# Flamingo block: gated time-decay context mixing, then gated SiLU feed-forward

A Trainium2 kernel in raw Bass, and a series of changes to it. Each change is traced through the code, then its result is given.

The kernel works through eight chunks of 512 tokens in nine runs: chunk 0 as two half runs, then one full run for each other chunk, most of them in a hardware loop. While `ffn` of one run passes through sixteen slots, the normalisation and scan work of the next run is issued in steps spread over the same slots, with run 2's starting already in slot 12 of run 0. Weights arrive in twelve pieces that are split into an fp16 high part and a bf16 low part; the four `w2` pieces first pass through a Hadamard transform, partly matmuls into `po` and partly butterfly stages of `sums` and `differences`. The raw pieces and the butterfly buffers `fw` alias memory that later holds activations and late weights. Each engine runs its own instruction list, and only counting semaphores order the engines, with `wait_split` turning a piece number into counts of `raw_lo_vector` and `raw_lo_pool`.

## The inputs

The reference program's inputs, by name, type and shape:

~~~text
x: float32 [16, 256, 512]
ctx_2048: float32 [16, 256, 512]
g_xattn: float32 [1]
g_ffn: float32 [1]
L0_xattn_time_decay: float32 [512]
L0_xattn_time_first: float32 [512]
L0_ffn_W1: float32 [2048, 512]
L0_ffn_W2: float32 [512, 2048]
L0_ffn_W3: float32 [2048, 512]
~~~

## The kernel

This version passes the check below.

~~~python
from contextlib import ExitStack
import numpy as np
import concourse.bass as bass
from concourse import mybir
F32 = mybir.dt.float32
F16 = mybir.dt.float16
BF16 = mybir.dt.bfloat16
I32 = mybir.dt.int32
ALU = mybir.AluOpType
ACT = mybir.ActivationFunctionType
P = 128
B, T, D, H = 16, 256, 512, 2048
TOK = 512
NB = TOK // T
CHUNKS = B * T // TOK
RUNS = CHUNKS + 1
KT = D // P
SLOTS = H // P
LAG = 2
HBUF = 4
EPS = 1e-5
F16_MAX = 65504.0
RSQRT_MAGIC = float(0x5F3759DF)
NEWTON = 3
LN_STEPS = 2 + 3 * NEWTON
WP = 4
PW = H // WP
FLYS = (3, 3, 3, 3)
STAT_STEP = [(0, 1), (2, 0), (11, 1), (13, 0)]
FRONT1_END = 11
SPLIT_SLOT = {0: 6, 2: 7, 4: 8, 6: 9, 8: 10, 10: 11}
LO_ON_VECTOR = (2, 3, 4, 5, 7, 9, 11)
def flamingo_block(nc, x_in, v_in, tdf_in, gx_in, gf_in, w1_in, w3_in, w2_in, had_in, out):
    with ExitStack() as ctx:
        def sb(name, shape, dt):
            return ctx.enter_context(nc.sbuf_tensor(name, shape, dt))
        def ps(name, shape):
            return ctx.enter_context(nc.psum_tensor(name, shape, F32))
        def sem(name):
            return ctx.enter_context(nc.semaphore(name))
        w1h, w1l = sb("w1h", [P, WP, KT, PW], F16), sb("w1l", [P, WP, KT, PW], BF16)
        w3h, w3l = sb("w3h", [P, WP, KT, PW], F16), sb("w3l", [P, WP, KT, PW], BF16)
        w2h, w2l = sb("w2h", [P, KT, SLOTS, P], F16), sb("w2l", [P, KT, SLOTS, P], BF16)
        xin = sb("xin", [P, KT, TOK], F32)
        v = sb("v", [P, KT, TOK], F32)
        x1 = sb("x1", [P, 2, KT, TOK], F32)
        xc = sb("xc", [P, KT, TOK], F32)
        ea = sb("ea", [P, KT, TOK], F32)
        eb = sb("eb", [P, KT, TOK], F32)
        bv = sb("bv", [P, KT, TOK], F32)
        psum2 = sb("psum2", [P, 2, TOK], F32)
        var_eps = sb("var_eps", [P, TOK], F32)
        rstd = sb("rstd", [P, TOK], F32)
        newton_tmp = sb("newton_tmp", [P, TOK], F32)
        xn = sb("xn", [P, 2, KT * TOK], F32)
        xnh = [xn[:, par, 0:KT * TOK // 2].bitcast(F16).rearrange("p (k n) -> p k n", k=KT)
               for par in range(2)]
        xnl = [xn[:, par, KT * TOK // 2:].bitcast(BF16).rearrange("p (k n) -> p k n", k=KT)
               for par in range(2)]
        work = sb("work", [P, 9 * TOK], F32)
        th = work[:, 0:2 * TOK].rearrange("p (b n) -> p b n", b=2)
        hf = work[:, 2 * TOK:4 * TOK].rearrange("p (b n) -> p b n", b=2)
        hh = work[:, 4 * TOK:6 * TOK].bitcast(F16).rearrange("p (b n) -> p b n", b=HBUF)
        hl = work[:, 6 * TOK:8 * TOK].bitcast(BF16).rearrange("p (b n) -> p b n", b=HBUF)
        ug = work[:, 8 * TOK:9 * TOK]
        had = sb("hadamard", [P, 2, P], F32)
        ones = sb("ones", [P, P], F32)
        cc = sb("cc", [P, 6, KT], F32)
        td, tf, exp_td, decay, bias_a, bias_b = (cc[:, i, :] for i in range(6))
        gt = sb("gt", [P, 4], F32)
        def last_pieces(w):
            return w[:, WP // 2:, :, :].rearrange("p a k n -> p (a k n)").bitcast(F32)
        raw = [x1[:, 1, :, :].rearrange("p k n -> p (k n)"), xn[:, 1, :],
               work[:, 0:4 * TOK], work[:, 4 * TOK:8 * TOK]]
        fw = [(last_pieces(w3h), last_pieces(w3l)), (last_pieces(w1h), last_pieces(w1l))]
        po = ps("po", [P, KT, TOK])
        pg = ps("pg", [P, TOK])
        pl = ps("pl", [P, TOK])
        pst = ps("pst", [P, 2, TOK])
        x_half, v_half = ([sem(f"{name}_half{h}") for h in range(2)] for name in "xv")
        x_loaded, v_loaded = sem("x_loaded"), sem("v_loaded")
        const_loaded, had_loaded = sem("const_loaded"), sem("had_loaded")
        raw_loaded = [sem(f"raw_loaded{i}") for i in range(4)]
        out_stored = [sem("out_stored0"), sem("out_stored1")]
        ones_set, biases = sem("ones_set"), sem("biases")
        cst_exp, cst_tanh, cst_decay = sem("cst_exp"), sem("cst_tanh"), sem("cst_decay")
        had_mm = sem("had_mm")
        had_read = sem("had_read")
        fly_add, fly_sub = sem("fly_add"), sem("fly_sub")
        raw_hi, raw_clamped = sem("raw_hi"), sem("raw_clamped")
        raw_lo_vector, raw_lo_pool = sem("raw_lo_vector"), sem("raw_lo_pool")
        pair_sum, chan_sum = sem("pair_sum"), sem("chan_sum")
        stat = sem("stat")
        centred, squared, normed = sem("centred"), sem("squared"), sem("normed")
        newton = sem("newton")
        exp_a, exp_b = sem("exp_a"), sem("exp_b")
        weighed = sem("weighed")
        scan_b, scan_a = sem("scan_b"), sem("scan_a")
        num_done, den_done = sem("num_done"), sem("den_done")
        rec_done, y_done, x1_done = sem("rec_done"), sem("y_done"), sem("x1_done")
        xn_hi, xn_lo = sem("xn_hi"), sem("xn_lo")
        gate, lin, down = sem("gate"), sem("lin"), sem("down")
        tanhed, gated, hidden = sem("tanhed"), sem("gated"), sem("hidden")
        hid_hi, hid_lo = sem("hid_hi"), sem("hid_lo")
        final = sem("final")
        down_tail, tail_stored = sem("down_tail"), sem("tail_stored")
        def wait(eng, s, count):
            if not isinstance(count, int) or count > 0:
                eng.wait_ge(s, count)
        class Run:
            def __init__(self, r, par=0, turn=0):
                self.r, self.par, self.turn = r, par, turn
                self.half = isinstance(r, int) and r < 2
                self.cols = slice(r * T, r * T + T) if self.half else slice(0, TOK)
                self.n = T if self.half else TOK
                self.batches = (r,) if self.half else range(NB)
            def previous(self):
                return Run(0) if self.half else Run(self.r - 1, 1 - self.par)
            def tile(self, j):
                return self.r * SLOTS + (j + 1)
            def downs(self, j):
                if self.half and self.r == 0:
                    return j + 1
                return self.r * SLOTS + (j + 1 - LAG)
            def nth(self, k, of):
                return self.r * of + (k + 1)
        def run_loop(eng, body, last=RUNS - 1):
            with eng.Fori(0, (last - 2) // 2) as i:
                for k in range(2):
                    body(Run(i * 2 + (2 + k), 1 - k, i))
        def front_steps(run, j):
            if not run.half:
                ahead = Run(run.r + 1, 1 - run.par, run.turn)
                return [(ahead, j)]
            at, start, end = run.r * SLOTS + j, FRONT1_END + 1, 2 * SLOTS - 1
            return ([(Run(1), e) for e in range(SLOTS) if e * FRONT1_END // (SLOTS - 1) == at] +
                    [(Run(2, 1), e) for e in range(SLOTS)
                     if start + e * (end - start) // (SLOTS - 1) == at])
        pieces = [("w1", 0), ("w3", 0)] + [("w2", q) for q in range(KT)]
        pieces += [(w, p) for p in range(1, WP) for w in ("w1", "w3")]
        W2_0, LATE = 2, 2 + KT
        place = [2, 3] + [0, 1] * (len(pieces) // 2 - 1)
        loads = [place[:n + 1].count(place[n]) for n in range(len(pieces))]
        parts = {"w1": (w1h, w1l), "w3": (w3h, w3l), "w2": (w2h, w2l)}
        def wait_split(eng, n):
            on_vector = sum(m < n for m in LO_ON_VECTOR)
            wait(eng, raw_lo_vector, on_vector)
            wait(eng, raw_lo_pool, n - on_vector)
        def hi_of(n):
            return parts[pieces[n][0]][0][:, pieces[n][1], :, :].rearrange("p a b -> p (a b)")
        def lo_of(n):
            return parts[pieces[n][0]][1][:, pieces[n][1], :, :].rearrange("p a b -> p (a b)")
        def split_source(n):
            q = n - W2_0
            return fw[q % 2][FLYS[q] % 2] if pieces[n][0] == "w2" else raw[place[n]]
        def weights_lo(eng, n, done):
            eng.wait_ge(raw_clamped, n + 1)
            eng.tensor_tensor(lo_of(n), split_source(n), hi_of(n), ALU.subtract).then_inc(done, 1)
        def butterfly(eng, q, stage, op, half, done):
            if stage == 0:
                eng.wait_ge(had_read, KT * q + KT)
                if q >= 2:
                    wait_split(eng, W2_0 + q - 1)
            else:
                eng.wait_ge(fly_add, sum(FLYS[:q]) + stage)
                eng.wait_ge(fly_sub, sum(FLYS[:q]) + stage)
            src, dst = (fw[q % 2][(stage + i) % 2] for i in range(2))
            inner = P << (FLYS[q] - 1 - stage)
            a = src.rearrange("p (o h i) -> p o h i", h=2, i=inner)
            b = dst.rearrange("p (o h i) -> p o h i", h=2, i=inner)
            eng.tensor_tensor(b[:, :, half, :], a[:, :, 0, :], a[:, :, 1, :], op).then_inc(done, 1)
        block = ctx.enter_context(nc.Block())
        @block.sync
        def _(sp):
            raw_in = {"w1": w1_in, "w3": w3_in, "w2": w2_in}
            def load_weights(n):
                if W2_0 + 2 <= n < LATE + 2:
                    sp.wait_ge(had_mm, KT * (n - W2_0 - 1))
                elif n >= LATE + 2:
                    wait_split(sp, n - 1)
                w, p = pieces[n]
                sp.dma_start(raw[place[n]], raw_in[w][p]).then_inc(raw_loaded[place[n]], 16)
            def load_half(dst, src, half, loaded):
                cols = slice(half * T, half * T + T)
                sp.dma_start(dst[:, :, cols], src[0][:, :, cols]).then_inc(loaded[half], 16)
            def load(c):
                sp.wait_ge(x1_done, c * KT + KT)
                sp.dma_start(xin[:, :, :], x_in[c]).then_inc(x_loaded, 16)
                sp.wait_ge(num_done, c * KT + KT)
                sp.dma_start(v[:, :, :], v_in[c]).then_inc(v_loaded, 16)
            def store(c, par):
                sp.wait_ge(final, c * KT + KT)
                sp.dma_start(out[c], x1[:, par, :, :]).then_inc(out_stored[par], 16)
            def steady(run):
                store(run.r - 2, 1 - run.par)
                load(run.r + 1)
            load_half(xin, x_in, 0, x_half)
            load_weights(0)
            sp.dma_start(cc[:, 0:2, :], tdf_in).then_inc(const_loaded, 16)
            sp.dma_start(gt[:, 0:1], gx_in.partition_broadcast(P)).then_inc(const_loaded, 16)
            sp.dma_start(gt[:, 1:2], gf_in.partition_broadcast(P)).then_inc(const_loaded, 16)
            sp.dma_start(had[:, :, :], had_in).then_inc(had_loaded, 16)
            load_weights(W2_0)
            load_weights(1)
            load_half(v, v_in, 0, v_half)
            load_weights(W2_0 + 1)
            load_half(xin, x_in, 1, x_half)
            load_half(v, v_in, 1, v_half)
            for n in range(W2_0 + 2, LATE):
                load_weights(n)
            for n in range(LATE, len(pieces)):
                load_weights(n)
            load(1)
            load(2)
            run_loop(sp, steady, last=RUNS - 3)
            steady(Run(RUNS - 3, 1))
            store(CHUNKS - 3, 1)
            store(CHUNKS - 2, 0)
            for d in range(KT):
                sp.wait_ge(final, CHUNKS * KT - KT + d + 1)
                sp.dma_start(out[CHUNKS - 1][:, d, :], x1[:, 1, d, :]).then_inc(tail_stored, 16)
            sp.wait_ge(out_stored[0], 16 * (CHUNKS // 2))
            sp.wait_ge(out_stored[1], 16 * (CHUNKS // 2 - 1))
            sp.wait_ge(tail_stored, 16 * KT)
        @block.tensor
        def _(pe):
            def statistic(run, k):
                bank = pst[:, k % 2, run.cols]
                if run.half:
                    if k == 0:
                        pe.wait_ge(x_half[run.r], 16)
                    elif k == 2:
                        pe.wait_ge(x1_done, run.nth(KT - 1, KT))
                    else:
                        pe.wait_ge(squared, run.nth(k // 2, 2))
                    src = (xin, eb, x1[:, 0, :, :], eb)[k][:, :, run.cols]
                    for t in range(KT):
                        mm = pe.matmul(bank, ones[:, :], src[:, t, :], start=(t == 0),
                                       stop=(t == KT - 1))
                    mm.then_inc(stat, 1)
                else:
                    pe.wait_ge(chan_sum, run.nth(k, 4) - 8)
                    if k % 2 == 0:
                        pe.wait_ge(centred, run.nth(k // 2, 2) - 1)
                    pe.matmul(bank, ones[:, :], psum2[:, 0, :], start=True, stop=True).then_inc(stat, 1)
            def hadamard(q):
                bits = KT - 1 if FLYS[q] == 2 else KT // 2
                n = W2_0 + q
                pe.wait_ge(raw_loaded[place[n]], 16 * loads[n])
                for g in range(KT):
                    wait(pe, had_read, KT * (q - 1) + g + 1)
                    sources = [s for s in range(KT) if (s ^ g) & ~bits == 0]
                    for s in sources:
                        negated = bin(g & s & bits).count("1") % 2
                        mm = pe.matmul(po[:, g, :], had[:, negated, :],
                                       raw[place[n]][:, s * TOK:(s + 1) * TOK],
                                       start=(s == sources[0]), stop=(s == sources[-1]))
                    mm.then_inc(had_mm, 1)
            def up(run, j, wh, wl, bank, freed, done):
                wait(pe, freed, run.tile(j - 1))
                piece, col = j // (PW // P), j % (PW // P) * P
                for k in range(KT):
                    hi, lo = wh[:, piece, k, col:col + P], wl[:, piece, k, col:col + P]
                    nh, nl = xnh[run.par][:, k, run.cols], xnl[run.par][:, k, run.cols]
                    pe.matmul(bank[:, 0:run.n], hi, nh, start=(k == 0), stop=False)
                    pe.matmul(bank[:, 0:run.n], hi, nl, start=False, stop=False)
                    mm = pe.matmul(bank[:, 0:run.n], lo, nh, start=False, stop=(k == KT - 1))
                mm.then_inc(done, 1)
            def down_tile(run, j, d):
                b, first = j % HBUF, j == 0 and not (run.half and run.r == 1)
                acc, h, l = po[:, d, run.cols], hh[:, b, run.cols], hl[:, b, run.cols]
                pe.matmul(acc, w2h[:, d, j, :], h, start=first, stop=False, skip_group_check=True)
                pe.matmul(acc, w2h[:, d, j, :], l, start=False, stop=False, skip_group_check=True)
                return pe.matmul(acc, w2l[:, d, j, :], h, start=False, stop=(j == SLOTS - 1),
                                 skip_group_check=True)
            def down_product(run, j):
                pe.wait_ge(hid_hi, run.tile(j))
                pe.wait_ge(hid_lo, run.tile(j))
                for d in range(KT):
                    if j == 0 and not run.half:
                        pe.wait_ge(final, run.nth(d, KT) - 2 * KT)
                    mm = down_tile(run, j, d)
                mm.then_inc(down, 1)
            def ffn(run, front=True):
                pe.wait_ge(xn_hi, run.nth(0, 1))
                pe.wait_ge(xn_lo, run.nth(0, 1))
                for j in range(SLOTS):
                    steps = front_steps(run, j) if front else []
                    if run.half and run.r == 0:
                        if j % (PW // P) == 0:
                            wait_split(pe, LATE + 2 * (j * P // PW) if j else W2_0)
                        if j == LAG:
                            wait_split(pe, LATE)
                    up(run, j, w1h, w1l, pg, gated, gate)
                    for ahead, step in steps:
                        if (step, 0) in STAT_STEP:
                            statistic(ahead, STAT_STEP.index((step, 0)))
                    up(run, j, w3h, w3l, pl, hidden, lin)
                    for ahead, step in steps:
                        if (step, 1) in STAT_STEP:
                            statistic(ahead, STAT_STEP.index((step, 1)))
                    if j >= LAG:
                        down_product(run, j - LAG)
                    elif not run.half:
                        down_product(run.previous(), SLOTS - LAG + j)
            pe.wait_ge(ones_set, 1)
            statistic(Run(0), 0)
            statistic(Run(0), 1)
            pe.wait_ge(had_loaded, 16)
            hadamard(0)
            hadamard(1)
            hadamard(2)
            statistic(Run(0), 2)
            statistic(Run(0), 3)
            hadamard(3)
            ffn(Run(0))
            ffn(Run(1))
            run_loop(pe, ffn)
            last = Run(RUNS - 1, 1)
            ffn(last, front=False)
            for d in range(KT):
                for j in range(SLOTS - LAG, SLOTS):
                    pe.wait_ge(hid_hi, last.tile(j))
                    pe.wait_ge(hid_lo, last.tile(j))
                    mm = down_tile(last, j, d)
                mm.then_inc(down_tail, 1)
        @block.scalar
        def _(act):
            def squares(run, k):
                act.wait_ge(centred, run.nth(k, 2))
                act.activation(eb[:, :, run.cols], xc[:, :, run.cols], ACT.Square).then_inc(squared, 1)
            def exps(run, e, bias, done):
                act.wait_ge(normed, run.nth(0, 2))
                for k in range(KT):
                    act.activation(e[:, k, run.cols], xc[:, k, run.cols], ACT.Exp,
                                   bias=bias[:, k:k + 1]).then_inc(done, 1)
            def norm_hi(run):
                act.wait_ge(normed, run.nth(1, 2))
                if not run.half:
                    act.wait_ge(lin, run.tile(-1) - SLOTS)
                act.copy(xnh[run.par][:, :, run.cols], xc[:, :, run.cols]).then_inc(xn_hi, 1)
            def tanh(run, j):
                act.wait_ge(gate, run.tile(j))
                wait(act, gated, run.tile(j - 2))
                act.activation(th[:, j % 2, 0:run.n], pg[:, 0:run.n], ACT.Tanh,
                               scale=0.5).then_inc(tanhed, 1)
            def weights_hi(n):
                if pieces[n][0] == "w2":
                    flown = sum(FLYS[:n - W2_0 + 1])
                    act.wait_ge(fly_add, flown)
                    act.wait_ge(fly_sub, flown)
                else:
                    act.wait_ge(raw_loaded[place[n]], 16 * loads[n])
                if n == LATE + 2:
                    wait_split(act, LATE)
                act.copy(hi_of(n), split_source(n)).then_inc(raw_hi, 1)
            def read_hadamard(q):
                if q >= 2:
                    act.wait_ge(fly_add, sum(FLYS[:q - 1]))
                    act.wait_ge(fly_sub, sum(FLYS[:q - 1]))
                    if FLYS[q - 2] % 2 == 0:
                        wait_split(act, W2_0 + q - 1)
                for g in range(KT):
                    act.wait_ge(had_mm, KT * q + g + 1)
                    act.mul(fw[q % 2][0][:, g * TOK:(g + 1) * TOK], po[:, g, :],
                            float(0.5 / np.sqrt(H))).then_inc(had_read, 1)
            def front_step(run, step):
                if step == 0:
                    squares(run, 0)
                elif step == 3:
                    exps(run, ea, bias_a, exp_a)
                    exps(run, eb, bias_b, exp_b)
                elif step == 11:
                    squares(run, 1)
                elif step == 14:
                    norm_hi(run)
            def ffn(run, front=True):
                for j in range(SLOTS):
                    tanh(run, j)
                    if run.half and run.r == 0 and j in SPLIT_SLOT:
                        weights_hi(SPLIT_SLOT[j])
                    for ahead, step in front_steps(run, j) if front else []:
                        front_step(ahead, step)
            act.wait_ge(const_loaded, 48)
            act.activation(exp_td, td, ACT.Exp).then_inc(cst_exp, 1)
            act.activation(gt[:, 2:4], gt[:, 0:2], ACT.Tanh).then_inc(cst_tanh, 1)
            act.wait_ge(cst_exp, 1)
            act.activation(decay, exp_td, ACT.Exp, scale=-1.0).then_inc(cst_decay, 1)
            act.wait_ge(biases, 2)
            weights_hi(0)
            squares(Run(0), 0)
            weights_hi(1)
            read_hadamard(0)
            exps(Run(0), eb, bias_b, exp_b)
            exps(Run(0), ea, bias_a, exp_a)
            read_hadamard(1)
            weights_hi(2)
            read_hadamard(2)
            squares(Run(0), 1)
            weights_hi(3)
            read_hadamard(3)
            norm_hi(Run(0))
            weights_hi(4)
            weights_hi(5)
            ffn(Run(0))
            ffn(Run(1))
            run_loop(act, ffn)
            ffn(Run(RUNS - 1, 1), front=False)
        @block.vector
        def _(dve):
            def centre(run, k):
                dve.wait_ge(stat, run.nth(2 * k, 4))
                if k == 0:
                    wait(dve, xn_hi, run.r)
                    wait(dve, xn_lo, run.r)
                else:
                    dve.wait_ge(x1_done, run.nth(KT - 1, KT))
                src = (xin if k == 0 else x1[:, run.par, :, :])[:, :, run.cols]
                mean = pst[:, 0:1, run.cols].to_broadcast([P, KT, run.n])
                dve.tensor_tensor(xc[:, :, run.cols], src, mean, ALU.subtract).then_inc(centred, 1)
            def rsqrt(run, k):
                base = run.r * (2 * LN_STEPS)
                at = k * LN_STEPS
                ve, rs, nt = (buf[:, 0:run.n] for buf in (var_eps, rstd, newton_tmp))
                dve.wait_ge(stat, run.nth(2 * k + 1, 4))
                dve.tensor_scalar(ve, pst[:, 1, run.cols], EPS, None, ALU.add).then_inc(newton, 1)
                dve.wait_ge(newton, base + (at + 1))
                dve.tensor_scalar(rs.bitcast(I32), ve.bitcast(I32), -0.5, RSQRT_MAGIC,
                                  ALU.mult, ALU.add).then_inc(newton, 1)
                for s in range(NEWTON):
                    step = at + 2 + 3 * s
                    dve.wait_ge(newton, base + step)
                    dve.tensor_tensor(nt, rs, rs, ALU.mult).then_inc(newton, 1)
                    dve.wait_ge(newton, base + (step + 1))
                    dve.scalar_tensor_tensor(out=nt, in0=nt, scalar=-0.5, in1=ve,
                                             op0=ALU.mult, op1=ALU.mult).then_inc(newton, 1)
                    dve.wait_ge(newton, base + (step + 2))
                    dve.scalar_tensor_tensor(out=rs, in0=nt, scalar=1.5, in1=rs,
                                             op0=ALU.add, op1=ALU.mult).then_inc(newton, 1)
            def normalise(run, k):
                dve.wait_ge(newton, run.nth(k, 2) * LN_STEPS)
                dve.wait_ge(squared, run.nth(k, 2))
                scale = rstd[:, 0:run.n].unsqueeze(1).to_broadcast([P, KT, run.n])
                dve.tensor_tensor(xc[:, :, run.cols], xc[:, :, run.cols], scale,
                                  ALU.mult).then_inc(normed, 1)
            def weigh(run):
                if run.half:
                    dve.wait_ge(v_half[run.r], 16)
                else:
                    dve.wait_ge(v_loaded, run.r * 16 - 16)
                cols = run.cols
                dve.wait_ge(exp_b, run.nth(KT - 1, KT))
                dve.tensor_tensor(bv[:, :, cols], eb[:, :, cols], v[:, :, cols],
                                  ALU.mult).then_inc(weighed, 1)
                dve.wait_ge(exp_a, run.nth(KT - 1, KT))
                dve.tensor_tensor(v[:, :, cols], ea[:, :, cols], v[:, :, cols],
                                  ALU.mult).then_inc(weighed, 1)
            def scan(run, buf, done):
                dve.wait_ge(weighed, run.nth(1, 2))
                for k in range(KT):
                    for b in run.batches:
                        seq = buf[:, k, b * T:(b + 1) * T]
                        last = dve.tensor_tensor_scan(seq, decay[:, k:k + 1].to_broadcast([P, T]), seq,
                                                      0.0, ALU.mult, ALU.add)
                    last.then_inc(done, 1)
            def reciprocal(run, k):
                dve.wait_ge(den_done, run.nth(k, KT))
                dve.reciprocal(eb[:, k, run.cols], eb[:, k, run.cols]).then_inc(rec_done, 1)
            def residual(run, k):
                dve.wait_ge(y_done, run.nth(k, KT))
                if k == 0 and not run.half:
                    wait_split(dve, len(pieces))
                dve.scalar_tensor_tensor(out=x1[:, run.par, k, run.cols], in0=bv[:, k, run.cols],
                                         scalar=gt[:, 2:3], in1=xin[:, k, run.cols], op0=ALU.mult,
                                         op1=ALU.add).then_inc(x1_done, 1)
            def norm_lo(run):
                dve.wait_ge(xn_hi, run.nth(0, 1))
                dve.tensor_tensor(xnl[run.par][:, :, run.cols], xc[:, :, run.cols],
                                  xnh[run.par][:, :, run.cols], ALU.subtract).then_inc(xn_lo, 1)
            def gate_times(run, j):
                wait(dve, hidden, run.tile(j - 1))
                dve.wait_ge(tanhed, run.tile(j))
                dve.scalar_tensor_tensor(out=ug[:, 0:run.n], in0=th[:, j % 2, 0:run.n], scalar=1.0,
                                         in1=pg[:, 0:run.n], op0=ALU.add,
                                         op1=ALU.mult).then_inc(gated, 1)
            def times_lin(run, j):
                dve.wait_ge(lin, run.tile(j))
                dve.wait_ge(gated, run.tile(j))
                wait(dve, hid_lo, run.tile(j - 2))
                dve.tensor_tensor(hf[:, j % 2, run.cols], ug[:, 0:run.n], pl[:, 0:run.n],
                                  ALU.mult).then_inc(hidden, 1)
            def hidden_hi(run, j):
                if not run.half or j >= HBUF:
                    dve.wait_ge(down, run.downs(j - HBUF))
                dve.wait_ge(hidden, run.tile(j))
                dve.tensor_scalar(hh[:, j % HBUF, run.cols], hf[:, j % 2, run.cols], F16_MAX, -F16_MAX,
                                  ALU.min, ALU.max).then_inc(hid_hi, 1)
            def finish(c, par, d, done, count):
                dve.wait_ge(done, count)
                dve.scalar_tensor_tensor(out=x1[:, par, d, :], in0=po[:, d, :], scalar=gt[:, 3:4],
                                         in1=x1[:, par, d, :], op0=ALU.mult,
                                         op1=ALU.add).then_inc(final, 1)
            def clamp(n):
                dve.wait_ge(raw_hi, n + 1)
                dve.tensor_scalar(hi_of(n), hi_of(n), F16_MAX, -F16_MAX, ALU.min,
                                  ALU.max).then_inc(raw_clamped, 1)
            def sums(q, stage):
                butterfly(dve, q, stage, ALU.add, 0, fly_add)
            def front_step_early(run, step):
                if step == 3:
                    normalise(run, 0)
                if 7 <= step <= 10:
                    reciprocal(run, step - 7)
                if step == 14:
                    normalise(run, 1)
            def front_step_late(run, step):
                if step == 0:
                    centre(run, 0)
                elif step == 2:
                    rsqrt(run, 0)
                elif step == 4:
                    weigh(run)
                elif step == 5:
                    scan(run, ea, scan_b)
                elif step == 6:
                    scan(run, v, scan_a)
                    if not isinstance(run.r, int):
                        dve.wait_ge(out_stored[run.par], run.turn * 16 + 16)
                elif 7 <= step <= 10:
                    residual(run, step - 7)
                elif step == 11:
                    centre(run, 1)
                elif step == 13:
                    rsqrt(run, 1)
                elif step == 14:
                    norm_lo(run)
            def ffn(run, front=True):
                for j in range(SLOTS):
                    steps = front_steps(run, j) if front else []
                    if j == LAG and not run.half:
                        for d in range(KT):
                            finish(run.r - 2, 1 - run.par, d, down, run.downs(-1))
                    gate_times(run, j)
                    if j > 0:
                        hidden_hi(run, j - 1)
                    elif not run.half or run.r > 0:
                        hidden_hi(run.previous(), SLOTS - 1)
                    if run.half and run.r == 0 and j in SPLIT_SLOT:
                        clamp(SPLIT_SLOT[j])
                    for ahead, step in steps[:1]:
                        front_step_early(ahead, step)
                    times_lin(run, j)
                    for ahead, step in steps[:1]:
                        front_step_late(ahead, step)
                    for ahead, step in steps[1:]:
                        front_step_early(ahead, step)
                        front_step_late(ahead, step)
                    if run.half and run.r == 0 and SPLIT_SLOT.get(j) in LO_ON_VECTOR:
                        weights_lo(dve, SPLIT_SLOT[j], raw_lo_vector)
            dve.memset(ones[:, :], 1.0 / D).then_inc(ones_set, 1)
            dve.wait_ge(const_loaded, 48)
            dve.tensor_scalar(bias_a, tf, -1.0, 0.0, ALU.mult, ALU.min).then_inc(biases, 1)
            dve.tensor_scalar(bias_b, tf, 0.0, None, ALU.min).then_inc(biases, 1)
            dve.wait_ge(cst_tanh, 1)
            dve.wait_ge(cst_decay, 1)
            a = Run(0)
            centre(a, 0)
            clamp(0)
            rsqrt(a, 0)
            normalise(a, 0)
            clamp(1)
            sums(0, 0)
            weigh(a)
            scan(a, ea, scan_b)
            scan(a, v, scan_a)
            sums(0, 1)
            sums(0, 2)
            for k in range(KT):
                reciprocal(a, k)
            sums(1, 0)
            clamp(2)
            weights_lo(dve, 2, raw_lo_vector)
            for k in range(KT):
                residual(a, k)
            centre(a, 1)
            sums(1, 1)
            sums(1, 2)
            rsqrt(a, 1)
            normalise(a, 1)
            clamp(3)
            norm_lo(a)
            weights_lo(dve, 3, raw_lo_vector)
            for stage in range(FLYS[2]):
                sums(2, stage)
            clamp(4)
            weights_lo(dve, 4, raw_lo_vector)
            for stage in range(FLYS[3]):
                sums(3, stage)
            clamp(5)
            weights_lo(dve, 5, raw_lo_vector)
            ffn(a)
            ffn(Run(1))
            run_loop(dve, ffn)
            last = Run(RUNS - 1, 1)
            ffn(last, front=False)
            hidden_hi(last, SLOTS - 1)
            for d in range(KT):
                finish(CHUNKS - 1, 1, d, down_tail, d + 1)
        @block.gpsimd
        def _(pool):
            def channel_sum(run, k):
                if k == 0:
                    pool.wait_ge(x_loaded, run.r * 16 - 16)
                elif k == 2:
                    pool.wait_ge(x1_done, run.nth(KT - 1, KT))
                else:
                    pool.wait_ge(squared, run.nth(k // 2, 2))
                pool.wait_ge(stat, run.nth(k, 4) - 1)
                src = (xin[:, :, :], eb[:, :, :], x1[:, run.par, :, :], eb[:, :, :])[k]
                pool.tensor_tensor(psum2[:, :, :], src[:, 0:2, :], src[:, 2:4, :],
                                   ALU.add).then_inc(pair_sum, 1)
                pool.wait_ge(pair_sum, run.nth(k, 4) - 8)
                pool.tensor_tensor(psum2[:, 0, :], psum2[:, 0, :], psum2[:, 1, :],
                                   ALU.add).then_inc(chan_sum, 1)
            def add_state(run, k, term, state, scanned, done):
                pool.wait_ge(scanned, run.nth(k, KT))
                t = term[:, k, run.cols].rearrange("p (b t) -> p b t", t=T)
                s = state[:, k, run.cols].rearrange("p (b t) -> p b t", t=T)
                pool.tensor_tensor(t[:, :, 1:T], t[:, :, 1:T], s[:, :, 0:T - 1], ALU.add)
                pool.tensor_tensor(t[:, :, 0:1], t[:, :, 0:1], s[:, :, 0:1],
                                   ALU.add).then_inc(done, 1)
            def quotient(run, k):
                pool.wait_ge(rec_done, run.nth(k, KT))
                pool.wait_ge(num_done, run.nth(k, KT))
                pool.tensor_tensor(bv[:, k, run.cols], bv[:, k, run.cols], eb[:, k, run.cols],
                                   ALU.mult).then_inc(y_done, 1)
            def hidden_lo(run, j):
                if not run.half or j >= HBUF:
                    pool.wait_ge(down, run.downs(j - HBUF))
                pool.wait_ge(hid_hi, run.tile(j))
                pool.tensor_tensor(hl[:, j % HBUF, run.cols], hf[:, j % 2, run.cols],
                                   hh[:, j % HBUF, run.cols], ALU.subtract).then_inc(hid_lo, 1)
            def differences(q, stage):
                butterfly(pool, q, stage, ALU.subtract, 1, fly_sub)
            def front_step(run, step):
                if step == 0 and not run.half:
                    channel_sum(run, 0)
                elif step == 1 and not run.half:
                    channel_sum(run, 1)
                elif step == 6:
                    for k in range(KT):
                        add_state(run, k, eb, ea, scan_b, den_done)
                elif step == 7:
                    for k in range(KT):
                        add_state(run, k, bv, v, scan_a, num_done)
                    quotient(run, 0)
                elif 8 <= step <= 10:
                    quotient(run, step - 7)
                    if step == 10 and not run.half:
                        channel_sum(run, 2)
                elif step == 12 and not run.half:
                    channel_sum(run, 3)
            def ffn(run, front=True):
                for j in range(SLOTS):
                    for ahead, step in front_steps(run, j) if front else []:
                        front_step(ahead, step)
                    if run.half and run.r == 0 and j in SPLIT_SLOT and SPLIT_SLOT[j] not in LO_ON_VECTOR:
                        weights_lo(pool, SPLIT_SLOT[j], raw_lo_pool)
                    if j > 0:
                        hidden_lo(run, j - 1)
                    elif not run.half or run.r > 0:
                        hidden_lo(run.previous(), SLOTS - 1)
            a = Run(0)
            weights_lo(pool, 0, raw_lo_pool)
            weights_lo(pool, 1, raw_lo_pool)
            differences(0, 0)
            for k in range(KT):
                add_state(a, k, eb, ea, scan_b, den_done)
            for k in range(KT):
                add_state(a, k, bv, v, scan_a, num_done)
            differences(0, 1)
            differences(0, 2)
            for k in range(KT):
                quotient(a, k)
            for q in range(1, KT):
                for stage in range(FLYS[q]):
                    differences(q, stage)
            ffn(a)
            ffn(Run(1))
            run_loop(pool, ffn)
            last = Run(RUNS - 1, 1)
            ffn(last, front=False)
            hidden_lo(last, SLOTS - 1)
def kernel(x, ctx_2048, g_xattn, g_ffn, L0_xattn_time_decay, L0_xattn_time_first,
           L0_ffn_W1, L0_ffn_W2, L0_ffn_W3):
    import concourse.bacc as bacc
    from concourse.bass_utils import run_bass_kernel_spmd
    def chunked(a):
        return np.ascontiguousarray(
            np.asarray(a).reshape(CHUNKS, TOK, KT, P).transpose(0, 3, 2, 1))
    def up_layout(w):
        return np.ascontiguousarray(
            np.asarray(w).reshape(WP, PW, KT, P).transpose(0, 3, 2, 1).reshape(WP, P, KT * PW))
    w2 = np.asarray(L0_ffn_W2).reshape(KT, P, SLOTS, P).transpose(0, 3, 2, 1).reshape(KT, P, SLOTS * P)
    per_channel = np.stack([np.asarray(L0_xattn_time_decay).reshape(KT, P).T,
                            np.asarray(L0_xattn_time_first).reshape(KT, P).T], axis=1)
    had = np.ones((1, 1), np.float32)
    while had.shape[0] < P:
        had = np.block([[had, had], [had, -had]])
    arrays = {
        "x_t": chunked(x), "ctx_t": chunked(ctx_2048), "tdf": np.ascontiguousarray(per_channel),
        "gx": np.asarray(g_xattn), "gf": np.asarray(g_ffn),
        "w1_t": up_layout(L0_ffn_W1), "w3_t": up_layout(L0_ffn_W3), "w2_t": np.ascontiguousarray(w2),
        "had_in": np.ascontiguousarray(np.stack([had, -had], axis=1)),
    }
    nc = bacc.Bacc("TRN2", target_bir_lowering=False, num_devices=1)
    args = [nc.dram_tensor(name, a.shape, F32, kind="ExternalInput").ap() for name, a in arrays.items()]
    out = nc.dram_tensor("out_t", (CHUNKS, P, KT, TOK), F32, kind="ExternalOutput").ap()
    flamingo_block(nc, *args, out)
    got = run_bass_kernel_spmd(nc, [arrays], core_ids=[0]).results[0]["out_t"]
    return np.asarray(got).transpose(0, 3, 2, 1).reshape(B, T, D)
~~~

## The check

Each version is built for the chip and then run in the instruction-level simulator with its race detector on. The run must end, and the outputs must be finite and agree with the reference within bounds. A version can fail by a data race (a PSUM bank conflict among them), a semaphore race, a deadlock, NaN or inf, wrong values, a read of memory that it has not written, or a refusal by the build. The simulator fills memory that was never written with NaN and refuses most reads of bytes that still belong to an earlier tile.

## Change 1, to the kernel above

~~~diff
--- before.py
+++ after.py
@@ -25,11 +25,11 @@
 LN_STEPS = 2 + 3 * NEWTON
 WP = 4
 PW = H // WP
-FLYS = (3, 3, 3, 3)
+FLYS = (3, 2, 2, 3)
 STAT_STEP = [(0, 1), (2, 0), (11, 1), (13, 0)]
 FRONT1_END = 11
-SPLIT_SLOT = {0: 6, 2: 7, 4: 8, 6: 9, 8: 10, 10: 11}
-LO_ON_VECTOR = (2, 3, 4, 5, 7, 9, 11)
+SPLIT_SLOT = {1: 6, 2: 7, 4: 8, 6: 9, 8: 10, 10: 11}
+LO_ON_VECTOR = (2, 3, 4, 5)
 def flamingo_block(nc, x_in, v_in, tdf_in, gx_in, gf_in, w1_in, w3_in, w2_in, had_in, out):
     with ExitStack() as ctx:
         def sb(name, shape, dt):
@@ -243,11 +243,11 @@
                     if k % 2 == 0:
                         pe.wait_ge(centred, run.nth(k // 2, 2) - 1)
                     pe.matmul(bank, ones[:, :], psum2[:, 0, :], start=True, stop=True).then_inc(stat, 1)
-            def hadamard(q):
+            def hadamard(q, g):
                 bits = KT - 1 if FLYS[q] == 2 else KT // 2
                 n = W2_0 + q
                 pe.wait_ge(raw_loaded[place[n]], 16 * loads[n])
-                for g in range(KT):
+                if True:
                     wait(pe, had_read, KT * (q - 1) + g + 1)
                     sources = [s for s in range(KT) if (s ^ g) & ~bits == 0]
                     for s in sources:
@@ -307,12 +307,17 @@
             statistic(Run(0), 0)
             statistic(Run(0), 1)
             pe.wait_ge(had_loaded, 16)
-            hadamard(0)
-            hadamard(1)
-            hadamard(2)
+            for q in range(2):
+                for g in range(KT):
+                    hadamard(q, g)
+            hadamard(2, 0)
             statistic(Run(0), 2)
+            hadamard(2, 1)
             statistic(Run(0), 3)
-            hadamard(3)
+            hadamard(2, 2)
+            hadamard(2, 3)
+            for g in range(KT):
+                hadamard(3, g)
             ffn(Run(0))
             ffn(Run(1))
             run_loop(pe, ffn)
@@ -377,8 +382,11 @@
             def ffn(run, front=True):
                 for j in range(SLOTS):
                     tanh(run, j)
-                    if run.half and run.r == 0 and j in SPLIT_SLOT:
-                        weights_hi(SPLIT_SLOT[j])
+                    if run.half and run.r == 0:
+                        if j == 0:
+                            weights_hi(LATE - 1)
+                        if j in SPLIT_SLOT:
+                            weights_hi(SPLIT_SLOT[j])
                     for ahead, step in front_steps(run, j) if front else []:
                         front_step(ahead, step)
             act.wait_ge(const_loaded, 48)
@@ -394,14 +402,13 @@
             exps(Run(0), eb, bias_b, exp_b)
             exps(Run(0), ea, bias_a, exp_a)
             read_hadamard(1)
+            squares(Run(0), 1)
             weights_hi(2)
             read_hadamard(2)
-            squares(Run(0), 1)
+            norm_hi(Run(0))
             weights_hi(3)
+            weights_hi(4)
             read_hadamard(3)
-            norm_hi(Run(0))
-            weights_hi(4)
-            weights_hi(5)
             ffn(Run(0))
             ffn(Run(1))
             run_loop(act, ffn)
@@ -550,6 +557,11 @@
                     for ahead, step in steps[:1]:
                         front_step_early(ahead, step)
                     times_lin(run, j)
+                    if run.half and run.r == 0 and j == 0:
+                        for stage in range(FLYS[-1]):
+                            sums(KT - 1, stage)
+                        clamp(LATE - 1)
+                        weights_lo(dve, LATE - 1, raw_lo_vector)
                     for ahead, step in steps[:1]:
                         front_step_late(ahead, step)
                     for ahead, step in steps[1:]:
@@ -573,31 +585,26 @@
             weigh(a)
             scan(a, ea, scan_b)
             scan(a, v, scan_a)
-            sums(0, 1)
-            sums(0, 2)
             for k in range(KT):
                 reciprocal(a, k)
-            sums(1, 0)
-            clamp(2)
-            weights_lo(dve, 2, raw_lo_vector)
+            sums(0, 1)
             for k in range(KT):
                 residual(a, k)
+            sums(0, 2)
             centre(a, 1)
+            sums(1, 0)
             sums(1, 1)
-            sums(1, 2)
             rsqrt(a, 1)
             normalise(a, 1)
+            clamp(2)
+            norm_lo(a)
+            weights_lo(dve, 2, raw_lo_vector)
+            sums(2, 0)
             clamp(3)
-            norm_lo(a)
             weights_lo(dve, 3, raw_lo_vector)
-            for stage in range(FLYS[2]):
-                sums(2, stage)
+            sums(2, 1)
             clamp(4)
             weights_lo(dve, 4, raw_lo_vector)
-            for stage in range(FLYS[3]):
-                sums(3, stage)
-            clamp(5)
-            weights_lo(dve, 5, raw_lo_vector)
             ffn(a)
             ffn(Run(1))
             run_loop(dve, ffn)
@@ -662,6 +669,9 @@
                     channel_sum(run, 3)
             def ffn(run, front=True):
                 for j in range(SLOTS):
+                    if run.half and run.r == 0 and j == 0:
+                        for stage in range(FLYS[-1]):
+                            differences(KT - 1, stage)
                     for ahead, step in front_steps(run, j) if front else []:
                         front_step(ahead, step)
                     if run.half and run.r == 0 and j in SPLIT_SLOT and SPLIT_SLOT[j] not in LO_ON_VECTOR:
@@ -678,11 +688,11 @@
                 add_state(a, k, eb, ea, scan_b, den_done)
             for k in range(KT):
                 add_state(a, k, bv, v, scan_a, num_done)
+            for k in range(KT):
+                quotient(a, k)
             differences(0, 1)
             differences(0, 2)
-            for k in range(KT):
-                quotient(a, k)
-            for q in range(1, KT):
+            for q in range(1, KT - 1):
                 for stage in range(FLYS[q]):
                     differences(q, stage)
             ffn(a)
~~~

The change uses two butterfly stages for the middle w2 pieces, interleaves the startup work, moves the last w2 split into slot 0 of `ffn(Run(0))`, and gives later low parts to gpsimd. Two things are to be checked: whether every `fly_add`, `fly_sub`, `had_read` and `squared` wait is reachable in the new engine orders, and whether `read_hadamard(3)` overwrites `fw[1][0]` only after piece 3 is split.

With `FLYS = (3, 2, 2, 3)` the running stage counts are 3, 5, 7 and 10, and `weights_hi(2)` to `weights_hi(5)` wait for exactly these. `statistic(Run(0), 3)` needs `squared` 2. `squares(Run(0), 1)` stands behind `read_hadamard(1)`, which leaves `had_read` at 8, and needs `centred` 2. `centre(a, 1)` follows `sums(0, 2)`, whose `fly_sub` 2 comes from `differences(0, 1)`, behind quotients whose reciprocals precede them. That frees `hadamard(2, 2)` and `hadamard(2, 3)`, so `had_mm` and then `had_read` reach 12. `read_hadamard(3)` precedes `ffn`, and `weights_hi(LATE - 1)` stands behind the `tanh` that slot 0's `sums` need. Every wait is reachable.

Two stages leave piece 3 in `fw[1][0]`, where `split_source(3)` reads it. Since `FLYS[1] % 2` is 0, `read_hadamard(3)` calls `wait_split(act, 4)`: `raw_lo_pool` 2 and `raw_lo_vector` 2. The second vector increment is `weights_lo(dve, 3, raw_lo_vector)`, which waits for `raw_clamped` 4 and so for `weights_hi(3)`. That call and `norm_hi(Run(0))` stand ahead of `read_hadamard(3)`, so this wait can be met, and behind it the overwrite follows both readers, `weights_hi(3)` and `weights_lo(dve, 3, raw_lo_vector)`.

Verdict: it passes the check.

Result: the version passed the check.

## Change 2, on top of change 1

~~~diff
--- before.py
+++ after.py
@@ -29,7 +29,7 @@
 STAT_STEP = [(0, 1), (2, 0), (11, 1), (13, 0)]
 FRONT1_END = 11
 SPLIT_SLOT = {1: 6, 2: 7, 4: 8, 6: 9, 8: 10, 10: 11}
-LO_ON_VECTOR = (2, 3, 4, 5)
+LO_ON_VECTOR = (2, 3, 4, 5, 7, 9, 11)
 def flamingo_block(nc, x_in, v_in, tdf_in, gx_in, gf_in, w1_in, w3_in, w2_in, had_in, out):
     with ExitStack() as ctx:
         def sb(name, shape, dt):
~~~

The change moves the low-part subtractions of pieces 7, 9 and 11 from gpsimd to the vector engine by extending `LO_ON_VECTOR`. Two things are to be checked: whether `raw_lo_vector` and `raw_lo_pool` increments match the counts `wait_split` computes, with each piece issued once, and whether each `weights_lo` at a vector slot's end can complete before the tensor engine's `wait_split` needs it.

`SPLIT_SLOT` holds pieces 6 to 11, and one test decides the engine: `in LO_ON_VECTOR` on vector, `not in LO_ON_VECTOR` on gpsimd. Vector issues 2, 3, 4 at startup, 5 in its slot 0 block, then 7, 9, 11; gpsimd issues 0, 1, 6, 8, 10. Both orders ascend, and `wait_split` counts from the same tuple: n = 8 gives vector 5 and pool 3, n = 10 gives 6 and 4, n = 12 gives 7 and 5. Each piece is counted once, on the semaphore its engine raises.

The tensor engine makes those three calls at j = 4, 8 and 12. Vector issues 7, 9 and 11 at the end of slots 2, 6 and 10. There `clamp` needs `raw_hi` 8, 10, 12 from the same scalar slots, and `hidden_hi` of tiles 5 and 9 needs `down` 2 and 6, from tensor slots 3 and 7. `load_weights(9)` waits for splits through piece 7 and `load_weights(11)` through piece 9, both from earlier slots. Nothing these slots need stands behind the tensor wait they release.

Verdict: it passes the check.

Result: the version passed the check.

## Change 3, on top of change 1

~~~diff
--- before.py
+++ after.py
@@ -16,7 +16,7 @@
 RUNS = CHUNKS + 1
 KT = D // P
 SLOTS = H // P
-LAG = 2
+LAG = 3
 HBUF = 4
 EPS = 1e-5
 F16_MAX = 65504.0
~~~

The change raises `LAG` from 2 to 3, so each down product is issued three slots after its tile's up products. Two things are to be checked: whether `hidden_hi` and `hidden_lo` reuse an `HBUF` slot of `hh` and `hl` only after its `down_product`, without a circular wait, and whether `downs` matches the `down` count across runs, including run 0's held tail and `finish`.

`hidden_hi(run, j)` is issued in vector slot j + 1 and waits for the down product of tile j − 4; `hidden_lo` uses the same count. The tensor engine now issues that product in slot (j − 4) + 3 = j − 1, and it needs `hid_hi` and `hid_lo` of tile j − 4, issued in slot j − 3. Each wait points to an earlier slot, so no circle closes. The pending tiles 13, 14 and 15 lie in buffers 1, 2 and 3 of `HBUF = 4`.

Run 0 raises `down` 13 times, matching `j + 1`. Run 1 has `downs(j)` = 16 + j − 2, so tiles 0 to 12 are 14 to 26. It writes columns 256 to 511 and leaves run 0's tail alone. In the loop `run.previous()` has a non-integer `r` and so full width: slots 0 to 2 of run 2 add both tails as 27, 28 and 29. `finish` at slot 3 waits for `downs(-1)` = 32 − 3 = 29, from tensor slot 2, and tile 0 of run 2 waits for `final` before restarting `po`.

Verdict: it passes the check.

Result: the version passed the check.
